# A change to a kernel

A Trainium2 kernel in raw Bass. Each change is traced through the code before it is run; then its result is given, and at the end why.

## The kernel

This version passes the check below. Parts that the changes do not touch are left out, as marked.

~~~python
from contextlib import ExitStack
import concourse.bass as bass
from concourse import mybir
P = 128
ALU = mybir.AluOpType
ACT = mybir.ActivationFunctionType
AX = mybir.AxisListType
F32 = mybir.dt.float32
BF16 = mybir.dt.bfloat16
I32 = mybir.dt.int32
U32 = mybir.dt.uint32
LN_EPS = 1e-5
DEN_EPS = 1e-6
TOP_K = 2
# ... lines 15 to 38 left out
):
    B, T, D = x.shape
    S = ctx_mem.shape[1]
    E = w13.shape[0]
    HEADS = 16
    HD = D // HEADS
    KC = D // P
    TT = T // P
    NT = B * TT
    HC = P // HD
    QH = HC // 2
    UNITS = TT * KC * 2
# ... lines 51 to 60 stand in the diff
        def sem(name):
            return ctx.enter_context(nc.semaphore(name))
        banks = [ctx.enter_context(nc.psum_tensor(f"bank{i}", [P, 512], F32)) for i in range(8)]
        A, BB, C, DD, EE, FF, GG, HH = banks
        def half(bank):
            return bank[:].rearrange("p (a n) -> p a n", a=2)
# ... lines 67 to 70 left out
        wv_sb = sb("wv_sb", [P, KC, D])
# ... lines 72 to 77 stand in the diff
        bv_row = sb("bv_row", [P, D])
# ... lines 79 to 82 left out
        before = sb("before", [P, P], BF16)
        ones_b = sb("ones_b", [P, P], BF16)
        head_mask = sb("head_mask", [P, HC])
# ... lines 86 to 96 stand in the diff
        rstd1 = sb("rstd1", [P, TT])
        z1 = sb("z1", [P, TT, D])
        xn_t = sb("xn_t", [P, KC, T])
        th = sb("th", [P, KC, T])
        gate = sb("gate", [P, KC, T])
        kg = sb("kg", [P, KC, T])
        kg1 = sb("kg1", [P, KC, T])
        ek = sb("ek", [P, KC, T])
        eq = sb("eq", [P, KC, T])
        q1 = sb("q1", [P, KC, T])
        q_t, k_t = q1, kg1
# ... lines 108 to 114 left out
        k_blk = sb("k_blk", [P, KC, HC, S])
# ... lines 116 to 120 left out
        z2 = sb("z2", [P, TT, D])
        z2_t = sb("z2_t", [P, KC, T])
        q2_t = sb("q2_t", [P, KC, T])
        mx = sb("mx", [P, 2, QH])
# ... lines 125 to 132 stand in the diff
        var3 = sb("var3", [P, TT])
        rstd3 = sb("rstd3", [P, TT])
        z3 = sb("z3", [P, TT, D])
# ... lines 136 to 144 left out
        score = sb("score", [P, TT, TOP_K])
        pick = sb("pick", [P, TT, TOP_K, E])
        pick_b = sb("pick_b", [P, TT, E], BF16)
# ... lines 148 to 155 stand in the diff
        cnt = sb("cnt", [P, E])
        tiles_i = sb("tiles_i", [P, E], I32)
        tiles = sb("tiles", [P, E])
        tile_end = sb("tile_end", [P, E])
        coef = sb("coef", [P, E])
        iota_t = sb("iota_t", [1, EXPERT_TILES])
        tile_e = sb("tile_e", [1, EXPERT_TILES])
# ... lines 163 to 185 stand in the diff
            sem(n) for n in ("stats1_s", "mv1_s", "var1_s", "rstd1_s", "z1_s", "z1t_p", "xnt_s"))
        gate_p, k_p, q_p, v_p, sc_p, av_p = (sem(n) for n in ("gate_p", "k_p", "q_p", "v_p", "sc_p", "av_p"))
        th_s, gate_s, kg_s, kg1_s, ek_s, q1_s, qt_s, kt_s, v_s, at_s, den_s, rden_s, x2_s = (
            sem(n) for n in ("th_s", "gate_s", "kg_s", "kg1_s", "ek_s", "q1_s", "qt_s", "kt_s", "v_s", "at_s", "den_s",
                             "rden_s", "x2_s"))
        ctxt_p, k2_p, v2_p, z2t_p, q2_p, s_p, pt_p, o_p, den2_p, y_p = (
# ... lines 192 to 195 left out
        max_s, sub_s, exp_s, pt_s, rec_s, ot_s, xb_s, x3_s = (
            sem(n) for n in ("max_s", "sub_s", "exp_s", "pt_s", "rec_s", "ot_s", "xb_s", "x3_s"))
        stats3_s, mv3_s, var3_s, rstd3_s, z3_s, z3t_p, x3t_s, lgt_p, lgt_s, lg_p, lg_s = (
            sem(n) for n in ("stats3_s", "mv3_s", "var3_s", "rstd3_s", "z3_s", "z3t_p", "x3t_s", "lgt_p", "lgt_s",
                             "lg_p", "lg_s"))
        top_s, topi_s, topf_s, diff_s, ediff_s, esum_s, erec_s, score_s, pick_s, pickb_s, rank_p = (
            sem(n) for n in ("top_s", "topi_s", "topf_s", "diff_s", "ediff_s", "esum_s", "erec_s", "score_s", "pick_s",
                             "pickb_s", "rank_p"))
        posx_s, base_s, posm_s, posf_s, pos_s, xs_s, scattered = (
# ... lines 205 to 221 stand in the diff
        vectors = (ln_g, ln_b, b_qkv[0:D], b_qkv[D:2 * D], b_gate, bq, bk)
# ... lines 223 to 226 left out
        def after(eng, s, count):
            if not isinstance(count, int) or count > 0:
                eng.wait_ge(s, count)
        def apart(eng):
            eng.nop(nofuse=True)
        @block.sync
        def _(sp):
            sp.dma_start(x_all[:, 0:TT, :], x_v[0]).then_inc(x_in, 16)
# ... lines 235 to 267 stand in the diff
                with nc.allow_non_contiguous_dma(reason="channels onto partitions, once"):
                    act.dma_start(cols[:, i, :], v.rearrange("(c p) -> p c", p=P)).then_inc(cols_in, 16)
# ... lines 270 to 275 stand in the diff
                act.wait_ge(z1t_p, b + 1)
# ... lines 277 to 316 left out
            def q2_scale(b):
                act.wait_ge(q2_p, b + 1)
                after(act, s_p, UNITS * b)
                for c in range(KC):
                    i = act.activation(q2_t[:, c, :], half(DD)[:, c, :], ACT.Identity, bias=cols2[:, 2, c:c + 1],
                                       scale=SCALE)
# ... lines 323 to 326 left out
            def p_copy(b, u):
                j, h0 = (u // 2) % 2, (u // 4) * HC + (u % 2) * QH
                act.wait_ge(pt_p, UNITS * b + u + 1)
                if u == 0:
                    after(act, o_p, b)
                bank = (GG, HH)[u % 2]
                act.copy(p_t[:, h0:h0 + QH, j * P:(j + 1) * P],
# ... lines 334 to 352 stand in the diff
                for u in range(UNITS + 1):
                    if has2 and u < UNITS:
                        soft_exp(j, u)
                    if has1 and u == 0:
                        gate_tanh(i)
                    if has1 and u == 1:
                        k2_bias(i)
                    if has1 and u == 3:
                        q_exp(i)
                    if has3 and u == 5:
                        x3_copy(l)
                    if has2 and 1 <= u < UNITS:
                        p_copy(j, u - 1)
                    if has1 and u == 1:
                        k_exp(i)
                    if more1 and u == 6:
                        norm_t(i + 1)
                if has1:
                    z2_copy(i)
                if has3:
# ... lines 373 to 393 stand in the diff
                after(act, eu_s, n - 1)
                act.activation(eth[:, s, :], (C, DD)[s][:, 0:D], ACT.Tanh, scale=0.5).then_inc(eth_s, 1)
            def tile_copy_h(n, s):
                act.wait_ge(eht_p, n + 1)
# ... lines 398 to 408 stand in the diff
            tile_step(0, 0)
            tile_step(1, 1)
            with act.Fori(1, EXPERT_TILES // 2 - 1) as m:
                n = 2 * m
                tile_step(n, 0)
# ... lines 414 to 426 stand in the diff
            g.memset(ident[:], 1.0)
# ... lines 428 to 430 left out
            g.memset(head_mask[:], 1.0)
# ... lines 432 to 438 stand in the diff
            g.iota(iota_t[:], [[1, EXPERT_TILES]], base=0, channel_multiplier=0,
# ... lines 440 to 445 stand in the diff
                g.affine_select(out=causal3[:, d], in_=causal3[:, d], compare_op=ALU.is_ge, fill=0.0, base=0,
                                pattern=[[1, P]], channel_multiplier=-1)
# ... lines 448 to 451 left out
            g.affine_select(out=head_mask[:], in_=head_mask[:], compare_op=ALU.is_ge, fill=0.0, base=0,
                            pattern=[[-HD, HC]], channel_multiplier=1).then_inc(zeroed, 1)
            pool.wait_ge(zeroed, 2)
# ... lines 455 to 461 stand in the diff
            g.tensor_scalar(cols2[:, 1, :], cols[:, BG, :], 0.5, None, ALU.mult).then_inc(cols_ready, 1)
            g.tensor_scalar(cols2[:, 2, :], cols[:, BQ2, :], SCALE, None, ALU.mult).then_inc(cols_ready, 1)
            def rstd(b, mv, mv_s, var, var_s, out_, out_s, twice, readers):
                pool.wait_ge(mv_s, b + 1)
                apart(pool)
                scale, offset = (1.0 + LN_EPS, LN_EPS * LN_EPS) if twice else (1.0, LN_EPS)
# ... lines 468 to 471 left out
            def k_blocks(b, c):
                pool.wait_ge(k2_s, b + 1)
                after(pool, s_p, UNITS * b - UNITS // KC * (KC - 1 - c))
                g.tensor_tensor(k_blk[:, c], k2[:, c:c + 1, :].to_broadcast([P, HC, S]),
                                head_mask[:].rearrange("p (h a) -> p h a", a=1).to_broadcast([P, HC, S]),
                                ALU.mult).then_inc(kblk_s, 1)
            def residual_bias(b):
                pool.wait_ge(x2_s, b + 1)
                pool.wait_ge(z2_s, b + 1)
                x2 = x_all[:, bass.ds(b * TT, TT), :]
# ... lines 482 to 488 stand in the diff
                for j in range(TT):
                    for k in range(TOP_K):
# ... lines 491 to 497 stand in the diff
                if has2:
                    residual_bias(j)
                if has3:
                    rstd(l, mv3, mv3_s, var3, var3_s, rstd3, rstd3_s, False, z3_s)
                if has1:
                    k_blocks(i, 0)
# ... lines 504 to 554 stand in the diff
                for m in range(KC):
# ... lines 556 to 559 left out
            def project_rows(bank, src, w, c0):
                for j in range(TT):
                    for c in range(KC):
                        i = pe.matmul(half(bank)[:, j, :], src[:, c, j * P:(j + 1) * P], w[:, c, c0:c0 + D],
                                      start=(c == 0), stop=(c == KC - 1))
                return i
# ... lines 566 to 600 left out
            def values(b):
# ... lines 602 to 607 stand in the diff
                pe.matmul(A[:, 0:D + 1], at[:, 2, :], v_ext[:, 1, :], start=False, stop=True).then_inc(av_p, 1)
# ... lines 609 to 627 left out
            def q2_proj(b):
                pe.wait_ge(z2t_s, b + 1)
                pe.wait_ge(x2_s, b + 1)
                project(DD, wq_sb, 0, z2_t).then_inc(q2_p, 1)
            def head_scores(b, u):
                c, j, h0 = u // 4, (u // 2) % 2, (u % 2) * QH
                if u == 0:
                    pe.wait_ge(q2t_s, b + 1)
# ... lines 636 to 641 stand in the diff
                pe.wait_ge(exp_s, UNITS * b + u + 1)
                after(pe, pt_s, UNITS * b + u - 1)
                bank = (GG, HH)[u % 2]
# ... lines 645 to 647 left out
            def head_values(b):
                pe.wait_ge(vpad_s, b + 1)
# ... lines 650 to 655 stand in the diff
                    for c in range(KC):
# ... lines 657 to 663 left out
            def out_proj(b):
                pe.wait_ge(ot_s, b + 1)
                project_rows(C, o_t, wo_sb, 0).then_inc(y_p, 1)
            def z3_turn(b):
                pe.wait_ge(z3_s, b + 1)
                turn_tiles(C, z3).then_inc(z3t_p, 1)
# ... lines 670 to 676 stand in the diff
                pe.wait_ge(lgt_s, b + 1)
                apart(pe)
# ... lines 679 to 681 left out
            def ranks(b):
                pe.wait_ge(pickb_s, b + 1)
                pe.wait_ge(lg_s, b + 1)
                pe.matmul(C[:, 0:E], before[:], pick_b[:, 0, :], start=True, stop=True)
                pe.matmul(C[:, E:2 * E], before[:], pick_b[:, 1, :], start=True, stop=False)
# ... lines 687 to 693 stand in the diff
                if has1:
                    ctx_turn(i)
                if has3:
                    head_values(l)
                for u in range(UNITS + 1):
                    if has2 and u < UNITS:
                        head_scores(j, u)
                    if has1 and u == 0:
                        gate_proj(i)
                    if has1 and u == 1:
                        k2_proj(i)
                    if has3 and u == 5:
                        z3_turn(l)
                    if has1 and u == 3:
                        q_proj(i)
                    if has2 and 1 <= u < UNITS:
                        p_turn(j, u - 1)
                    if has1 and u == 1:
                        k_proj(i)
                    if has3 and u == 2:
# ... lines 714 to 719 stand in the diff
                        values(i)
                    if has3 and u == 6:
                        logits_t(l)
                    if more1 and u == 6:
                        z1_turn(i + 1)
                if has3:
                    logits(l)
                if has1:
# ... lines 728 to 752 stand in the diff
                for c in range(KC):
                    i = pe.transpose((A, BB)[s][:, c * P:(c + 1) * P], xe[:, s, c * P:(c + 1) * P], ident[:])
                i.then_inc(xet_p, 1)
            def tile_up(n, s):
                e = nc.tensor.value_load(tab_e[0:1, bass.ds(n, 1)], min_val=0, max_val=E - 1)
                pe.wait_ge(xet_s, n + 1)
                after(pe, eh_s, n - 1)
                for c in range(KC):
                    i = pe.matmul((C, DD)[s][:], xe_t[:, s, c, :], w13_sb[:, bass.ds(e, 1), c, :].squeeze(1),
                                  start=(c == 0), stop=(c == KC - 1))
                i.then_inc(h_p, 1)
            def tile_turn_h(n, s):
# ... lines 765 to 768 left out
                i.then_inc(eht_p, 1)
            def tile_down(n, s):
                e = nc.tensor.value_load(tab_e[0:1, bass.ds(n, 1)], min_val=0, max_val=E - 1)
                pe.wait_ge(eht_s, n + 1)
                after(pe, ey_s, n - 1)
                for c in range(KC):
# ... lines 775 to 791 stand in the diff
                tile_step(n, 0)
# ... lines 793 to 817 stand in the diff
                after(dve, readers, b)
                apart(dve)
# ... lines 820 to 900 left out
            def soft_shift(b, u):
                bank = (EE, FF)[u % 2][:, 0:QH * S].rearrange("p (h s) -> p h s", h=QH)
# ... lines 903 to 970 left out
            def place(b):
                dve.wait_ge(rank_p, b + 1)
                dve.tensor_tensor(posx[:], C[:, 0:TT * E].rearrange("p (j e) -> p j e", j=TT),
                                  base[:].rearrange("p (a e) -> p a e", a=1).to_broadcast([P, TT, E]),
                                  ALU.add).then_inc(posx_s, 1)
                dve.wait_ge(posx_s, b + 1)
                dve.tensor_tensor(base[:], C[:, 2 * E:3 * E], base[:], ALU.add).then_inc(base_s, 1)
                for k in range(TOP_K):
# ... lines 979 to 991 stand in the diff
                if has2:
                    v_place(j)
                for u in range(UNITS):
                    if has2:
                        soft_shift(j, u)
                    if more1 and u == 0:
                        moments1(i + 1)
                    if has1 and u == 1:
                        k_gated(i)
                        k_plus(i)
                    if has3 and u == 2:
                        residual2(l)
                        moments3(l)
                    if u == 3:
                        if more1:
                            norm1(i + 1)
                        if has1:
                            q_elu(i)
                            k_elu(i)
                        if has3:
                            norm3(l)
                        if has1:
# ... lines 1014 to 1019 stand in the diff
                    if has3 and u == 6:
                        logits_copy(l)
                    if has1 and u == 6:
                        norm2(i)
# ... lines 1024 to 1043 stand in the diff
            dve.wait_ge(tab_step, 1)
            dve.tensor_scalar(tiles_i[:], cnt[:], 1.0 / P, 0.5 - 0.5 / P, ALU.mult, ALU.add).then_inc(tab_step, 1)
# ... lines 1046 to 1064 left out
            dve.tensor_reduce(tile_r[:], past_c, AX.X, ALU.add).then_inc(tab_step, 1)
            dve.tensor_scalar(tab_e[:], tile_e[:], float(E - 1), None, ALU.min).then_inc(tab_step, 1)
            dve.wait_ge(tab_step, t0 + 5)
            dve.scalar_tensor_tensor(out=tile_r[:], in0=iota_t[:], scalar=float(P), in1=tile_r[:], op0=ALU.mult,
# ... lines 1069 to 1089 stand in the diff
                dve.scalar_tensor_tensor(out=eu[:, s, :], in0=eth[:, s, :], scalar=1.0, in1=bank[:, 0:D], op0=ALU.add,
                                         op1=ALU.mult).then_inc(eu_s, 1)
                dve.wait_ge(eu_s, n + 1)
                after(dve, eht_p, n - 1)
                dve.scalar_tensor_tensor(out=eh[:, s, :], in0=eu[:, s, :], scalar=0.5, in1=bank[:, D:2 * D],
# ... lines 1095 to 1132 stand in the diff
    from concourse import mybir as _mybir
# ... lines 1134 to 1163 left out
~~~

## The check

Each version is built for the chip and then run in the instruction-level simulator with its race detector on. The run must end, and the outputs must be finite and agree with the reference within bounds. A version can fail by a data race, a semaphore race, a deadlock, NaN or inf, wrong values, a read of memory that it has not written, or a refusal by the build. The simulator fills memory that was never written with NaN and refuses most reads of bytes that still belong to an earlier tile.

## Change 1, to the kernel above

~~~diff
--- before.py
+++ after.py
@@ -51,10 +51,12 @@
     SCALE = float(HD) ** -0.5
     REGION = B * T + P
     IDLE_ROW = E * REGION
+    ROW = D + 1
+    RESULTS = B * T * TOP_K
     EXPERT_TILES = TOP_K * NT + E
     PR = 4
-    rows_in = nc.dram_tensor("rows_in", (IDLE_ROW + P, D), F32, kind="Internal").ap()
-    rows_out = nc.dram_tensor("rows_out", (EXPERT_TILES * P, D), F32, kind="Internal").ap()
+    rows_in = nc.dram_tensor("rows_in", (IDLE_ROW + P, ROW), F32, kind="Internal").ap()
+    rows_out = nc.dram_tensor("rows_out", (RESULTS, D), F32, kind="Internal").ap()
     with ExitStack() as ctx:
         def sb(name, shape, dt=F32):
             return ctx.enter_context(nc.sbuf_tensor(name, shape, dt))
@@ -72,6 +74,9 @@
         wo_sb = sb("wo_sb", [P, KC, D])
         router_sb = sb("router_sb", [P, KC, E])
         w13_sb = sb("w13_sb", [P, E, KC, 2 * D])
+        w2_sb = sb("w2_sb", [P, E, KC, D])
+        w13s_sb = sb("w13s_sb", [P, KC, 2 * D])
+        w2s_sb = sb("w2s_sb", [P, KC, D])
         cols = sb("cols", [P, 8, KC])
         G_, B_, BQ, BK, BG, BQ2, BK2 = range(7)
         cols2 = sb("cols2", [P, 4, KC])
@@ -86,11 +91,8 @@
         pair_ones = sb("pair_ones", [S, 2, 2 * HD])
         minus_half = sb("minus_half", [P, TT])
         iota_e = sb("iota_e", [P, E])
-        zeros = sb("zeros", [P, D])
+        pad_rows = sb("pad_rows", [P, ROW])
         x_all = sb("x_all", [P, NT, D])
-        x3n_t = sb("x3n_t", [P, KC, B * T])
-        pos_f = sb("pos_f", [P, NT, TOP_K])
-        pos_all = sb("pos_all", [P, NT, TOP_K], I32)
         stats1 = sb("stats1", [P, TT, 6])
         mv1 = sb("mv1", [P, TT, 2])
         var1 = sb("var1", [P, TT])
@@ -125,8 +127,6 @@
         pr = sb("pr", [P, PR, QH, S])
         p_full = sb("p_full", [P, HEADS, T])
         p_t = p_full[0:S]
-        assert E * KC * D <= HEADS * T
-        w2_sb = p_full[:].rearrange("p h t -> p (h t)")[:, 0:E * KC * D].rearrange("p (e c n) -> p e c n", e=E, c=KC)
         o_t = sb("o_t", [P, KC, T])
         stats3 = sb("stats3", [P, TT, 6])
         mv3 = sb("mv3", [P, TT, 2])
@@ -148,8 +148,13 @@
         base = sb("base", [P, E])
         posx = sb("posx", [P, TT, E])
         posm = sb("posm", [P, TT, TOP_K, E])
+        pos_f = sb("pos_f", [P, TT, TOP_K])
         pos_cur = sb("pos_cur", [P, TT, TOP_K], I32)
-        xs = sb("xs", [P, TT, TOP_K, D])
+        xs = sb("xs", [P, TT, TOP_K, ROW])
+        dest = sb("dest", [P, TT, TOP_K])
+        x3n_t = sb("x3n_t", [P, KC, T])
+        sth = sb("sth", [P, KC, T])
+        sh = sb("sh", [P, KC, T])
         iota_p = sb("iota_p", [P, 1])
         ebase = sb("ebase", [P, E])
         pad_i = sb("pad_i", [P, E], I32)
@@ -163,23 +168,20 @@
         tile_r = sb("tile_r", [1, EXPERT_TILES])
         tab_e = sb("tab_e", [1, EXPERT_TILES], I32)
         tab_r = sb("tab_r", [1, EXPERT_TILES], I32)
-        assert EXPERT_TILES * E <= 2 * KC * T and KC * 3 * D <= KC * HC * S
+        assert 2 * EXPERT_TILES * E <= PR * QH * S
         pr_flat = pr[:].rearrange("p a h s -> p (a h s)")
         past, past_c = (pr_flat[0:1, k * EXPERT_TILES * E:(k + 1) * EXPERT_TILES * E]
                         .rearrange("p (n e) -> p n e", e=E) for k in range(2))
-        assert NT * TOP_K * (E - 1) <= KC * T and 2 * EXPERT_TILES * E + NT * TOP_K <= PR * QH * S
-        beyond, beyond_c = (t[:].rearrange("p c t -> p (c t)")[:, 0:NT * TOP_K * (E - 1)]
-                            .rearrange("p (n e) -> p n e", e=E - 1) for t in (ek, q1))
-        moved = pr_flat[:, 2 * EXPERT_TILES * E:2 * EXPERT_TILES * E + NT * TOP_K]
-        k_blk_flat = k_blk[:].rearrange("p c h s -> p (c h s)")
-        w13s_sb = k_blk_flat[:, 0:KC * 2 * D].rearrange("p (c n) -> p c n", c=KC)
-        w2s_sb = k_blk_flat[:, KC * 2 * D:KC * 3 * D].rearrange("p (c n) -> p c n", c=KC)
-        xe, xe_t, eth, eu, eh, eh_t, ey = (t[:] for t in (z1, xn_t, th, gate, kg, kg1, ek))
+        xe = sb("xe", [P, 2, ROW])
+        dest_all = sb("dest_all", [P, EXPERT_TILES])
+        dest_i = sb("dest_i", [P, 2], I32)
+        xe_t, eth, eu, eh, eh_t, ey = (t[:] for t in (xn_t, th, gate, kg, kg1, ek))
         xe_t = xe_t.rearrange("p s (c t) -> p s c t", c=KC)
         eh_t = eh_t.rearrange("p s (c t) -> p s c t", c=KC)
-        sth, su, sh, sum1, sum2, fin = (t[:] for t in (eq, q1, q_t, k_t, z2, z3))
-        got = xs[:].rearrange("p j k d -> p (j k) d")
-        pos_now = sb("pos_now", [P, TT, TOP_K], I32)
+        GOT = 4
+        assert B % GOT == 0 and GOT * TT * TOP_K * D <= HEADS * T
+        got = p_full[:].rearrange("p h t -> p (h t)")[:, 0:GOT * TT * TOP_K * D].rearrange(
+            "p (g j k d) -> p g j k d", g=GOT, j=TT, k=TOP_K)
         x_in, ctx_in, w_in, cols_in, exp_w_in = (sem(n) for n in ("x_in", "ctx_in", "w_in", "cols_in", "exp_w_in"))
         cols_ready, const, zeroed = sem("cols_ready"), sem("const"), sem("zeroed")
         stats1_s, mv1_s, var1_s, rstd1_s, z1_s, z1t_p, xnt_s = (
@@ -205,17 +207,20 @@
             sem(n) for n in ("posx_s", "base_s", "posm_s", "posf_s", "pos_s", "xs_s", "scattered"))
         base0_s, vones_s, padi_s, padded, idle_in, tab_step, tab_s = (
             sem(n) for n in ("base0_s", "vones_s", "padi_s", "padded", "idle_in", "tab_step", "tab_s"))
-        moved_s = sem("moved_s")
         shared_in, w2_in = sem("shared_in"), sem("w2_in")
         xe_in = [sem("xe_in0"), sem("xe_in1")]
-        xet_p, xet_s, h_p, eth_s, eu_s, eh_s, eht_p, eht_s, ey_p, ey_s, ey_out = (
+        ey_out = [sem("ey_out0"), sem("ey_out1")]
+        xet_p, xet_s, h_p, eth_s, eu_s, eh_s, eht_p, eht_s, ey_p, ey_s, dest_s = (
             sem(n) for n in ("xet_p", "xet_s", "h_p", "eth_s", "eu_s", "eh_s", "eht_p", "eht_s", "ey_p", "ey_s",
-                             "ey_out"))
-        a_p, b_p, sth_s, su_s, sh_s, sy_p, posn_s, got_s, sum1_s, sum2_s, fin_s, fin_out = (
-            sem(n) for n in ("a_p", "b_p", "sth_s", "su_s", "sh_s", "sy_p", "posn_s", "got_s", "sum1_s", "sum2_s",
-                             "fin_s", "fin_out"))
+                             "dest_s"))
+        a_p, b_p, sth_s, su_s, sh_s, sy_p, x4_s = (
+            sem(n) for n in ("a_p", "b_p", "sth_s", "su_s", "sh_s", "sy_p", "x4_s"))
+        xdest_s, dstep_s, sum1_s, fin_s, fin_out, dest0_s = (
+            sem(n) for n in ("xdest_s", "dstep_s", "sum1_s", "fin_s", "fin_out", "dest0_s"))
+        got_in = [sem(f"got_in{k}") for k in range(GOT)]
         x_v = x.rearrange("b (j p) d -> b p j d", p=P)
         out_v = out.rearrange("b (j p) d -> b p j d", p=P)
+        got_v = rows_out.rearrange("(b j p k) d -> b p j k d", j=TT, p=P, k=TOP_K)
         weights = ((wg_sb, w_gate), (wqkv_sb, w_qkv), (wk_sb, wk_t), (wv_sb, wv_t), (wq_sb, wq_t), (wo_sb, wo_t),
                    (router_sb, router_t))
         shared_weights = ((w13s_sb, w13s), (w2s_sb, w2s))
@@ -235,33 +240,36 @@
             sp.dma_start(ctx_sb[:], ctx_mem[0]).then_inc(ctx_in, 16)
             for dst, src in weights:
                 sp.dma_start(dst[:], src.rearrange("(c p) n -> p c n", p=P)).then_inc(w_in, 16)
+            for dst, src in shared_weights:
+                sp.dma_start(dst[:], src.rearrange("(c p) n -> p c n", p=P)).then_inc(shared_in, 16)
             with sp.Fori(1, B) as b:
                 sp.wait_ge(x_in, 16 * b)
                 sp.dma_start(x_all[:, bass.ds(b * TT, TT), :], x_v[bass.ds(b, 1)].squeeze(0)).then_inc(x_in, 16)
                 sp.wait_ge(ctxt_p, b)
                 sp.dma_start(ctx_sb[:], ctx_mem[bass.ds(b, 1)].squeeze(0)).then_inc(ctx_in, 16)
-            sp.wait_ge(o_p, B)
-            sp.dma_start(w2_sb, w2.rearrange("e (c p) n -> p e c n", p=P)).then_inc(w2_in, 16)
-            sp.wait_ge(s_p, UNITS * B)
-            for dst, src in shared_weights:
-                sp.dma_start(dst, src.rearrange("(c p) n -> p c n", p=P)).then_inc(shared_in, 16)
             sp.wait_ge(scattered, 16 * B * TT * TOP_K)
             sp.wait_ge(padded, 16 * E)
             sp.wait_ge(idle_in, 16)
             sp.wait_ge(tab_s, 1)
             def load_tile(n, s):
                 row = nc.sync.value_load(tab_r[0:1, bass.ds(n, 1)], min_val=0, max_val=IDLE_ROW)
-                after(sp, xet_p, n - 1)
+                after(sp, xet_s, n - 1)
                 sp.dma_start(xe[:, s, :], rows_in[bass.ds(row, P), :]).then_inc(xe_in[s], 16)
             load_tile(0, 0)
             load_tile(1, 1)
             with sp.Fori(1, EXPERT_TILES // 2) as m:
                 load_tile(2 * m, 0)
                 load_tile(2 * m + 1, 1)
-            with sp.Fori(0, B) as b:
-                sp.wait_ge(fin_s, b + 1)
-                sp.dma_start(out_v[bass.ds(b, 1)].squeeze(0), fin).then_inc(fin_out, 16)
-            sp.wait_ge(fin_out, 16 * B)
+            sp.wait_ge(ey_out[0], 8 * EXPERT_TILES)
+            sp.wait_ge(ey_out[1], 8 * EXPERT_TILES)
+            def load_got(b, k):
+                after(sp, fin_s, b - GOT + 1)
+                sp.dma_start(got[:, k], got_v[bass.ds(b, 1)].squeeze(0)).then_inc(got_in[k], 16)
+            for b in range(GOT):
+                load_got(b, b)
+            with sp.Fori(1, B // GOT) as m:
+                for k in range(GOT):
+                    load_got(GOT * m + k, k)
         @block.scalar
         def _(act):
             for i, v in enumerate(vectors):
@@ -270,6 +278,7 @@
             for dst, v in rows:
                 act.dma_start(dst[:], v.rearrange("(a d) -> a d", a=1).to_broadcast([P, D])).then_inc(cols_in, 16)
             act.dma_start(w13_sb[:], w13.rearrange("e (c p) n -> p e c n", p=P)).then_inc(exp_w_in, 16)
+            act.dma_start(w2_sb[:], w2.rearrange("e (c p) n -> p e c n", p=P)).then_inc(exp_w_in, 16)
             act.wait_ge(cols_in, N_COLS)
             act.wait_ge(cols_ready, 4)
             def norm_t(b):
@@ -334,19 +343,24 @@
                          bank[0:S, :].rearrange("s (h t) -> s h t", h=QH)).then_inc(pt_s, 1)
             def x3_copy(b):
                 act.wait_ge(z3t_p, b + 1)
-                act.copy(x3n_t[:, :, bass.ds(b * T, T)], half(C)).then_inc(x3t_s, 1)
+                after(act, b_p, b)
+                act.copy(x3n_t[:], half(C)).then_inc(x3t_s, 1)
             def scale_rows(b):
                 act.wait_ge(score_s, b + 1)
                 after(act, scattered, 16 * TT * TOP_K * b)
                 for j in range(TT):
                     for k in range(TOP_K):
-                        i = act.activation(xs[:, j, k, :], z3[:, j, :], ACT.Copy, scale=score[:, j, k:k + 1])
+                        i = act.activation(xs[:, j, k, 0:D], z3[:, j, :], ACT.Copy, scale=score[:, j, k:k + 1])
                 i.then_inc(xs_s, 1)
+            def shared_tanh(b):
+                act.wait_ge(a_p, b + 1)
+                after(act, sh_s, b)
+                act.activation(sth[:], half(EE), ACT.Tanh, scale=0.5).then_inc(sth_s, 1)
             def router_exp(b):
                 act.wait_ge(diff_s, b + 1)
                 after(act, score_s, b)
                 act.activation(ediff[:], diff[:], ACT.Exp).then_inc(ediff_s, 1)
-            def turn(i, has1, has2, has3, more1):
+            def turn(i, has1, has2, has3, more1, has4=True):
                 j, l = i - 1, i - 2
                 if has1:
                     ctx_copy(i)
@@ -373,21 +387,25 @@
                     router_exp(l)
                 if has2:
                     p_copy(j, UNITS - 1)
+                if has3:
+                    shared_tanh(l)
                 if has1:
                     q2_scale(i)
                 if has3:
                     scale_rows(l)
             norm_t(0)
-            for i in range(3):
-                turn(i, True, i >= 1, i >= 2, True)
-            with act.Fori(3, B - 1) as i:
+            for i in range(4):
+                turn(i, True, i >= 1, i >= 2, True, i >= 3)
+            with act.Fori(4, B - 1) as i:
                 turn(i, True, True, True, True)
             turn(B - 1, True, True, True, False)
             turn(B, False, True, True, False)
             turn(B + 1, False, False, True, False)
+            turn(B + 2, False, False, False, False)
             def tile_copy_x(n, s):
                 act.wait_ge(xet_p, n + 1)
                 after(act, h_p, n - 1)
+                act.copy(dest_all[:, bass.ds(n, 1)], xe[:, s, D:D + 1])
                 act.copy(xe_t[:, s], (A, BB)[s][:, 0:D].rearrange("p (c t) -> p c t", c=KC)).then_inc(xet_s, 1)
             def tile_tanh(n, s):
                 act.wait_ge(h_p, n + 1)
@@ -398,11 +416,11 @@
                 after(act, ey_p, n - 1)
                 act.copy(eh_t[:, s], (EE, FF)[s][:, 0:D].rearrange("p (c t) -> p c t", c=KC)).then_inc(eht_s, 1)
             def tile_step(n, s, ahead2=True, ahead1=True):
+                if ahead1:
+                    tile_tanh(n + 1, 1 - s)
                 if ahead2:
                     tile_copy_x(n + 2, s)
                 tile_copy_h(n, s)
-                if ahead1:
-                    tile_tanh(n + 1, 1 - s)
             tile_copy_x(0, 0)
             tile_copy_x(1, 1)
             tile_tanh(0, 0)
@@ -414,13 +432,10 @@
                 tile_step(n + 1, 1)
             tile_step(EXPERT_TILES - 2, 0, ahead2=False)
             tile_step(EXPERT_TILES - 1, 1, ahead2=False, ahead1=False)
-            def shared_tanh(b):
-                act.wait_ge(a_p, b + 1)
-                after(act, su_s, b)
-                act.activation(sth, half(A), ACT.Tanh, scale=0.5).then_inc(sth_s, 1)
-            shared_tanh(0)
-            with act.Fori(1, B) as b:
-                shared_tanh(b)
+            with act.Fori(0, B) as b:
+                act.wait_ge(fin_s, b + 1)
+                act.dma_start(out_v[bass.ds(b, 1)].squeeze(0), x_all[:, bass.ds(b * TT, TT), :]).then_inc(fin_out, 16)
+            act.wait_ge(fin_out, 16 * B)
         @block.gpsimd
         def _(pool):
             g = nc.gpsimd
@@ -432,7 +447,9 @@
             g.memset(pair_ones[:], 0.0)
             g.memset(minus_half[:], -0.5)
             g.memset(v_pad[:], 0.0)
-            g.memset(zeros[:], 0.0)
+            g.memset(pad_rows[:], 0.0)
+            g.iota(dest[:], [[P * TOP_K, TT], [1, TOP_K]], base=0, channel_multiplier=TOP_K,
+                   allow_small_or_imprecise_dtypes=True)
             g.iota(iota_e[:], [[1, E]], base=0, channel_multiplier=0, allow_small_or_imprecise_dtypes=True)
             g.iota(ebase[:], [[REGION, E]], base=0, channel_multiplier=0, allow_small_or_imprecise_dtypes=True)
             g.iota(iota_p[:], [[0, 1]], base=0, channel_multiplier=1, allow_small_or_imprecise_dtypes=True)
@@ -440,6 +457,8 @@
                    allow_small_or_imprecise_dtypes=True)
             g.memset(v_ext[:, :, D:D + 1], 1.0).then_inc(zeroed, 1)
             pool.wait_ge(zeroed, 1)
+            g.iota(pad_rows[:, D:ROW], [[0, 1]], base=RESULTS, channel_multiplier=1,
+                   allow_small_or_imprecise_dtypes=True)
             g.affine_select(out=ident[:], in_=ident[:], compare_op=ALU.is_equal, fill=0.0, base=0,
                             pattern=[[-1, P]], channel_multiplier=1)
             for d in (0, 2):
@@ -455,7 +474,7 @@
             g.affine_select(out=head_mask[:], in_=head_mask[:], compare_op=ALU.is_ge, fill=0.0, base=HD - 1,
                             pattern=[[HD, HC]], channel_multiplier=-1).then_inc(const, 1)
             pool.wait_ge(const, 1)
-            g.dma_start(rows_in[IDLE_ROW:IDLE_ROW + P, :], zeros[:]).then_inc(idle_in, 16)
+            g.dma_start(rows_in[IDLE_ROW:IDLE_ROW + P, :], pad_rows[:]).then_inc(idle_in, 16)
             pool.wait_ge(cols_in, N_COLS)
             g.memset(cols2[:, 3, :], 0.5).then_inc(cols_ready, 1)
             g.tensor_scalar(cols2[:, 0, :], cols[:, BQ, :], 1.0, None, ALU.add).then_inc(cols_ready, 1)
@@ -482,7 +501,16 @@
                 g.tensor_tensor(x2, x2,
                                 bo_row[:].rearrange("p (a d) -> p a d", a=1).to_broadcast([P, TT, D]),
                                 ALU.add).then_inc(xb_s, 1)
+            def mark_rows(b):
+                after(pool, scattered, 16 * TT * TOP_K * b)
+                after(pool, dstep_s, b)
+                apart(pool)
+                g.tensor_copy(xs[:, :, :, D:ROW].squeeze(3), dest[:]).then_inc(xdest_s, 1)
+                pool.wait_ge(xdest_s, b + 1)
+                apart(pool)
+                g.tensor_scalar(dest[:], dest[:], float(T * TOP_K), None, ALU.add).then_inc(dstep_s, 1)
             def scatter(b):
+                pool.wait_ge(xdest_s, b + 1)
                 pool.wait_ge(xs_s, b + 1)
                 pool.wait_ge(pos_s, b + 1)
                 apart(pool)
@@ -491,7 +519,7 @@
                         g.indirect_dma_start(
                             out=rows_in[:], out_offset=bass.IndirectOffsetOnAxis(ap=pos_cur[:, j, k:k + 1], axis=0),
                             in_=xs[:, j, k, :], in_offset=None).then_inc(scattered, 16)
-            def turn(i, has1, has2, has3, more1):
+            def turn(i, has1, has2, has3, more1, has4=True):
                 j, l = i - 1, i - 2
                 if more1:
                     rstd(i + 1, mv1, mv1_s, var1, var1_s, rstd1, rstd1_s, True, z1_s)
@@ -504,51 +532,38 @@
                     rstd(i, mv2, mv2_s, var2, var2_s, rstd2, rstd2_s, False, z2_s)
                     k_blocks(i, 1)
                 if has3:
+                    mark_rows(l)
                     scatter(l)
             rstd(0, mv1, mv1_s, var1, var1_s, rstd1, rstd1_s, True, z1_s)
-            for i in range(3):
-                turn(i, True, i >= 1, i >= 2, True)
-            with pool.Fori(3, B - 1) as i:
+            for i in range(4):
+                turn(i, True, i >= 1, i >= 2, True, i >= 3)
+            with pool.Fori(4, B - 1) as i:
                 turn(i, True, True, True, True)
             turn(B - 1, True, True, True, False)
             turn(B, False, True, True, False)
             turn(B + 1, False, False, True, False)
+            turn(B + 2, False, False, False, False)
             pool.wait_ge(padi_s, 1)
             for e in range(E):
                 g.indirect_dma_start(out=rows_in[:], out_offset=bass.IndirectOffsetOnAxis(ap=pad_i[:, e:e + 1], axis=0),
-                                     in_=zeros[:], in_offset=None).then_inc(padded, 16)
+                                     in_=pad_rows[:], in_offset=None).then_inc(padded, 16)
             def store_tile(n, s):
+                pool.wait_ge(xet_s, n + 1)
+                after(pool, ey_out[s], (n - s) * 8)
+                apart(pool)
+                g.tensor_copy(dest_i[:, s:s + 1], dest_all[:, bass.ds(n, 1)]).then_inc(dest_s, 1)
+                pool.wait_ge(dest_s, n + 1)
                 pool.wait_ge(ey_s, n + 1)
-                after(pool, ey_out, 16 * n)
-                g.dma_start(rows_out[bass.ds(n * P, P), :], ey[:, s, :]).then_inc(ey_out, 16)
+                apart(pool)
+                g.indirect_dma_start(out=rows_out[:],
+                                     out_offset=bass.IndirectOffsetOnAxis(ap=dest_i[:, s:s + 1], axis=0),
+                                     in_=ey[:, s, :], in_offset=None,
+                                     bounds_check=RESULTS - 1, oob_is_err=False).then_inc(ey_out[s], 16)
             store_tile(0, 0)
             store_tile(1, 1)
             with pool.Fori(1, EXPERT_TILES // 2) as m:
                 store_tile(2 * m, 0)
                 store_tile(2 * m + 1, 1)
-            pool.wait_ge(ey_out, 16 * EXPERT_TILES)
-            pool.wait_ge(moved_s, 4)
-            def gather(b):
-                after(pool, got_s, 16 * TT * TOP_K * b)
-                g.tensor_copy(pos_now[:], pos_all[:, bass.ds(b * TT, TT), :]).then_inc(posn_s, 1)
-                pool.wait_ge(posn_s, b + 1)
-                after(pool, sum1_s, b)
-                apart(pool)
-                for j in range(TT):
-                    for k in range(TOP_K):
-                        g.indirect_dma_start(
-                            out=got[:, j * TOP_K + k, :], out_offset=None, in_=rows_out[:],
-                            in_offset=bass.IndirectOffsetOnAxis(ap=pos_now[:, j, k:k + 1], axis=0),
-                        ).then_inc(got_s, 16)
-                pool.wait_ge(got_s, 16 * TT * TOP_K * (b + 1))
-                g_v = got.rearrange("p (j k) d -> p j k d", k=TOP_K)
-                g.tensor_tensor(sum1, g_v[:, :, 0, :], g_v[:, :, 1, :], ALU.add).then_inc(sum1_s, 1)
-                pool.wait_ge(sum1_s, b + 1)
-                after(pool, fin_s, b)
-                g.tensor_tensor(sum2, sum1, x_all[:, bass.ds(b * TT, TT), :], ALU.add).then_inc(sum2_s, 1)
-            gather(0)
-            with pool.Fori(1, B) as b:
-                gather(b)
         @block.tensor
         def _(pe):
             def project(bank, w, c0, src, n=T):
@@ -602,6 +617,7 @@
                 pe.wait_ge(at_s, b + 1)
                 pe.wait_ge(v_s, b + 1)
                 pe.wait_ge(kg_s, b + 1)
+                after(pe, x4_s, b - 2)
                 pe.wait_ge(q1_s, b + 1)
                 pe.matmul(DD[:, 0:D + 1], at[:, 0, :], v_ext[:, 0, :], start=True, stop=True)
                 pe.matmul(A[:, 0:D + 1], at[:, 1, :], v_ext[:, 0, :], start=True, stop=False)
@@ -636,6 +652,8 @@
                 if u % 4 == 0:
                     pe.wait_ge(kblk_s, KC * b + c + 1)
                 after(pe, sub_s, UNITS * b + u - 1)
+                if u < 2:
+                    after(pe, (su_s, sh_s)[u], b - 1)
                 pe.matmul((EE, FF)[u % 2][:, 0:QH * S], q2_t[:, c, j * P:(j + 1) * P],
                           k_blk[:, c, h0:h0 + QH, :], start=True, stop=True).then_inc(s_p, 1)
             def p_turn(b, u):
@@ -650,6 +668,8 @@
                 pe.wait_ge(pt_s, UNITS * (b + 1))
                 if not isinstance(b, int) or b + 2 <= B:
                     pe.wait_ge(q2t_s, b + 2 if not isinstance(b, int) else min(b + 2, B))
+                if isinstance(b, int):
+                    after(pe, x4_s, b - 1)
                 for bank, w, done in ((DD, pair_ones, den2_p), (C, None, o_p)):
                     if w is None:
                         after(pe, base_s, b)
@@ -670,7 +690,7 @@
             def logits_t(b):
                 pe.wait_ge(x3t_s, b + 1)
                 for c in range(KC):
-                    i = pe.matmul(C[0:E, 0:T], router_sb[:, c, :], x3n_t[:, c, bass.ds(b * T, T)],
+                    i = pe.matmul(C[0:E, 0:T], router_sb[:, c, :], x3n_t[:, c, :],
                                   start=(c == 0), stop=(c == KC - 1))
                 i.then_inc(lgt_p, 1)
             def logits(b):
@@ -687,7 +707,21 @@
                 pe.matmul(C[:, E:2 * E], ones_b[:], pick_b[:, 0, :], start=False, stop=True)
                 pe.matmul(C[:, 2 * E:3 * E], ones_b[:], pick_b[:, 0, :], start=True, stop=False)
                 pe.matmul(C[:, 2 * E:3 * E], ones_b[:], pick_b[:, 1, :], start=False, stop=True).then_inc(rank_p, 1)
-            def turn(i, has1, has2, has3, more1):
+            def shared_up(b, bank, w0, done):
+                pe.wait_ge(x3t_s, b + 1)
+                pe.wait_ge(sub_s, UNITS * (b + 2) if not isinstance(b, int) else UNITS * min(b + 2, B))
+                for m in range(KC):
+                    for c in range(KC):
+                        i = pe.matmul(half(bank)[:, m, :], w13s_sb[:, c, w0 + m * P:w0 + (m + 1) * P],
+                                      x3n_t[:, c, :], start=(c == 0), stop=(c == KC - 1))
+                i.then_inc(done, 1)
+            def shared_down(b):
+                pe.wait_ge(sh_s, b + 1)
+                pe.wait_ge(kg_s, b + 4 if not isinstance(b, int) else min(b + 4, B))
+                if isinstance(b, int):
+                    pe.wait_ge(rec_s, min(b + 2, B))
+                project_rows(DD, sh, w2s_sb, 0).then_inc(sy_p, 1)
+            def turn(i, has1, has2, has3, more1, has4=True):
                 j, l = i - 1, i - 2
                 if has2:
                     v2_proj(j)
@@ -714,6 +748,8 @@
                         out_proj(l)
                     if has1 and u == 3:
                         v_proj(i)
+                    if has4 and u == 4:
+                        shared_down(i - 3)
                     if has1 and u == 4:
                         scores(i)
                     if has1 and u == 5:
@@ -728,25 +764,28 @@
                     z2_turn(i)
                 if has2:
                     p_turn(j, UNITS - 1)
+                if has3:
+                    shared_up(l, EE, 0, a_p)
                 if has1:
                     q2_proj(i)
                 if has3:
+                    shared_up(l, FF, D, b_p)
                     ranks(l)
             pe.wait_ge(const, 1)
             pe.wait_ge(w_in, 16 * len(weights))
             z1_turn(0)
-            for i in range(3):
-                turn(i, True, i >= 1, i >= 2, True)
-            with pe.Fori(3, B - 1) as i:
+            for i in range(4):
+                turn(i, True, i >= 1, i >= 2, True, i >= 3)
+            with pe.Fori(4, B - 1) as i:
                 turn(i, True, True, True, True)
             turn(B - 1, True, True, True, False)
             turn(B, False, True, True, False)
             turn(B + 1, False, False, True, False)
-            pe.wait_ge(exp_w_in, 16)
-            pe.wait_ge(w2_in, 16)
+            turn(B + 2, False, False, False, False)
+            pe.wait_ge(exp_w_in, 32)
             pe.wait_ge(tab_s, 1)
             pe.wait_ge(base_s, B)
-            pe.wait_ge(x3_s, B)
+            pe.wait_ge(x4_s, B)
             def tile_turn_x(n, s):
                 pe.wait_ge(xe_in[s], (n - s) * 8 + 16)
                 after(pe, xet_s, n - 1)
@@ -775,17 +814,18 @@
                     i = pe.matmul((GG, HH)[s][:, 0:D], eh_t[:, s, c, :], w2_sb[:, bass.ds(e, 1), c, :].squeeze(1),
                                   start=(c == 0), stop=(c == KC - 1))
                 i.then_inc(ey_p, 1)
-            def tile_step(n, s, ahead2=True, ahead1=True):
+            def tile_step(n, s, ahead2=True, ahead1=True, behind=True):
+                if ahead1:
+                    tile_up(n + 1, 1 - s)
                 if ahead2:
                     tile_turn_x(n + 2, s)
+                if behind:
+                    tile_down(n - 1, 1 - s)
                 tile_turn_h(n, s)
-                if ahead1:
-                    tile_up(n + 1, 1 - s)
-                tile_down(n, s)
             tile_turn_x(0, 0)
             tile_turn_x(1, 1)
             tile_up(0, 0)
-            tile_step(0, 0)
+            tile_step(0, 0, behind=False)
             tile_step(1, 1)
             with pe.Fori(1, EXPERT_TILES // 2 - 1) as m:
                 n = 2 * m
@@ -793,25 +833,7 @@
                 tile_step(n + 1, 1)
             tile_step(EXPERT_TILES - 2, 0, ahead2=False)
             tile_step(EXPERT_TILES - 1, 1, ahead2=False, ahead1=False)
-            pe.wait_ge(shared_in, 32)
-            pe.wait_ge(xet_s, EXPERT_TILES)
-            def shared_up(b):
-                after(pe, sh_s, b)
-                for bank, w0, done in ((A, 0, a_p), (BB, D, b_p)):
-                    for m in range(KC):
-                        for c in range(KC):
-                            i = pe.matmul(half(bank)[:, m, :], w13s_sb[:, c, w0 + m * P:w0 + (m + 1) * P],
-                                          x3n_t[:, c, bass.ds(b * T, T)], start=(c == 0), stop=(c == KC - 1))
-                    i.then_inc(done, 1)
-            def shared_down(b):
-                pe.wait_ge(sh_s, b + 1)
-                after(pe, fin_s, b)
-                project_rows(C, sh, w2s_sb, 0).then_inc(sy_p, 1)
-            shared_up(0)
-            shared_down(0)
-            with pe.Fori(1, B) as b:
-                shared_up(b)
-                shared_down(b)
+            tile_down(EXPERT_TILES - 1, 1)
         @block.vector
         def _(dve):
             def moments(b, stats, stats_s, mv, mv_s, readers):
@@ -979,13 +1001,26 @@
                     i = dve.tensor_tensor(posm[:, :, k, :], pick[:, :, k, :], posx[:], ALU.mult)
                 i.then_inc(posm_s, 1)
                 dve.wait_ge(posm_s, b + 1)
-                pos_b = pos_f[:, bass.ds(b * TT, TT), :]
-                dve.tensor_reduce(pos_b, posm[:], AX.X, ALU.add).then_inc(posf_s, 1)
+                dve.tensor_reduce(pos_f[:], posm[:], AX.X, ALU.add).then_inc(posf_s, 1)
                 dve.wait_ge(posf_s, b + 1)
                 after(dve, scattered, 16 * TT * TOP_K * b)
                 apart(dve)
-                dve.tensor_copy(pos_cur[:], pos_b).then_inc(pos_s, 1)
-            def turn(i, has1, has2, has3, more1):
+                dve.tensor_copy(pos_cur[:], pos_f[:]).then_inc(pos_s, 1)
+            def shared_gate(b):
+                dve.wait_ge(sth_s, b + 1)
+                dve.scalar_tensor_tensor(out=sth[:], in0=sth[:], scalar=1.0, in1=half(EE), op0=ALU.add,
+                                         op1=ALU.mult).then_inc(su_s, 1)
+            def shared_mult(b):
+                dve.wait_ge(su_s, b + 1)
+                dve.wait_ge(b_p, b + 1)
+                after(dve, sy_p, b)
+                dve.scalar_tensor_tensor(out=sh[:], in0=sth[:], scalar=0.5, in1=half(FF), op0=ALU.mult,
+                                         op1=ALU.mult).then_inc(sh_s, 1)
+            def residual3(b):
+                dve.wait_ge(sy_p, b + 1)
+                x3 = x_all[:, bass.ds(b * TT, TT), :]
+                dve.tensor_tensor(x3, half(DD), x3, ALU.add).then_inc(x4_s, 1)
+            def turn(i, has1, has2, has3, more1, has4=True):
                 j, l = i - 1, i - 2
                 if has3:
                     soft_divide(l)
@@ -1014,6 +1049,8 @@
                             v_bias(i)
                     if has1 and u == 4:
                         mask(i)
+                    if has4 and u == 4:
+                        residual3(i - 3)
                     if has1 and u == 5:
                         residual1(i)
                         moments2(i)
@@ -1024,20 +1061,23 @@
                 if has3:
                     choose(l)
                     score_rows(l)
+                    shared_gate(l)
                     place(l)
+                    shared_mult(l)
             dve.wait_ge(const, 1)
             dve.wait_ge(cols_in, N_COLS)
             dve.tensor_copy(base[:], ebase[:]).then_inc(base0_s, 1)
             dve.wait_ge(base0_s, 1)
             moments1(0)
             norm1(0)
-            for i in range(3):
-                turn(i, True, i >= 1, i >= 2, True)
-            with dve.Fori(3, B - 1) as i:
+            for i in range(4):
+                turn(i, True, i >= 1, i >= 2, True, i >= 3)
+            with dve.Fori(4, B - 1) as i:
                 turn(i, True, True, True, True)
             turn(B - 1, True, True, True, False)
             turn(B, False, True, True, False)
             turn(B + 1, False, False, True, False)
+            turn(B + 2, False, False, False, False)
             dve.wait_ge(base_s, B)
             dve.tensor_scalar(pad_i[:], base[:], iota_p[:, 0:1], None, ALU.add).then_inc(padi_s, 1)
             dve.tensor_tensor(cnt[:], base[:], ebase[:], ALU.subtract).then_inc(tab_step, 1)
@@ -1069,21 +1109,6 @@
                                      op1=ALU.add).then_inc(tab_step, 1)
             dve.wait_ge(tab_step, t0 + 6)
             dve.tensor_scalar(tab_r[:], tile_r[:], float(IDLE_ROW), None, ALU.min).then_inc(tab_s, 1)
-            n_pos = NT * TOP_K
-            pos_flat = pos_f[:].rearrange("p n k -> p (n k)")
-            pos_wide = pos_flat.rearrange("p (n a) -> p n a", a=1).to_broadcast([P, n_pos, E - 1])
-            dve.tensor_tensor(beyond, pos_wide,
-                              ebase[:, 1:E].rearrange("p (a e) -> p a e", a=1).to_broadcast([P, n_pos, E - 1]),
-                              ALU.is_ge).then_inc(moved_s, 1)
-            dve.wait_ge(moved_s, 1)
-            dve.tensor_tensor(beyond_c, beyond,
-                              coef[:, 0:E - 1].rearrange("p (a e) -> p a e", a=1).to_broadcast([P, n_pos, E - 1]),
-                              ALU.mult).then_inc(moved_s, 1)
-            dve.wait_ge(moved_s, 2)
-            dve.tensor_reduce(moved, beyond_c, AX.X, ALU.add).then_inc(moved_s, 1)
-            dve.wait_ge(moved_s, 3)
-            dve.tensor_tensor(pos_all[:].rearrange("p n k -> p (n k)"), pos_flat, moved,
-                              ALU.subtract).then_inc(moved_s, 1)
             def tile_silu(n, s):
                 bank = (C, DD)[s]
                 dve.wait_ge(eth_s, n + 1)
@@ -1095,38 +1120,37 @@
                                          op0=ALU.mult, op1=ALU.mult).then_inc(eh_s, 1)
             def tile_copy_y(n, s):
                 dve.wait_ge(ey_p, n + 1)
-                after(dve, ey_out, 16 * (n - 1))
+                after(dve, ey_out[s], (n - s) * 8)
                 dve.tensor_copy(ey[:, s, :], (GG, HH)[s][:, 0:D]).then_inc(ey_s, 1)
             dve.wait_ge(kt_s, B)
             dve.wait_ge(h_p, 1)
             tile_silu(0, 0)
+            tile_silu(1, 1)
             def tile_pair(n):
+                tile_copy_y(n - 1, 1)
                 tile_silu(n + 1, 1)
                 tile_copy_y(n, 0)
                 tile_silu(n + 2, 0)
-                tile_copy_y(n + 1, 1)
-            tile_pair(0)
+            tile_copy_y(0, 0)
+            tile_silu(2, 0)
             with dve.Fori(1, EXPERT_TILES // 2 - 1) as m:
                 tile_pair(2 * m)
+            tile_copy_y(EXPERT_TILES - 3, 1)
             tile_silu(EXPERT_TILES - 1, 1)
             tile_copy_y(EXPERT_TILES - 2, 0)
             tile_copy_y(EXPERT_TILES - 1, 1)
-            def shared_expert(b):
-                dve.wait_ge(sth_s, b + 1)
-                dve.scalar_tensor_tensor(out=su, in0=sth, scalar=1.0, in1=half(A), op0=ALU.add,
-                                         op1=ALU.mult).then_inc(su_s, 1)
-                dve.wait_ge(su_s, b + 1)
-                dve.wait_ge(b_p, b + 1)
-                after(dve, sy_p, b)
-                dve.scalar_tensor_tensor(out=sh, in0=su, scalar=0.5, in1=half(BB), op0=ALU.mult,
-                                         op1=ALU.mult).then_inc(sh_s, 1)
-                dve.wait_ge(sy_p, b + 1)
-                dve.wait_ge(sum2_s, b + 1)
-                after(dve, fin_out, 16 * b)
-                dve.tensor_tensor(fin, half(C), sum2, ALU.add).then_inc(fin_s, 1)
-            shared_expert(0)
-            with dve.Fori(1, B) as b:
-                shared_expert(b)
+            def add_got(b, k):
+                dve.wait_ge(got_in[k], (b - k) * (16 // GOT) + 16)
+                x4 = x_all[:, bass.ds(b * TT, TT), :]
+                apart(dve)
+                dve.tensor_tensor(x4, got[:, k, :, 0, :], x4, ALU.add).then_inc(sum1_s, 1)
+                dve.wait_ge(sum1_s, b + 1)
+                dve.tensor_tensor(x4, got[:, k, :, 1, :], x4, ALU.add).then_inc(fin_s, 1)
+            for b in range(GOT):
+                add_got(b, b)
+            with dve.Fori(1, B // GOT) as m:
+                for k in range(GOT):
+                    add_got(GOT * m + k, k)
 def kernel(**inputs):
     import numpy as _np
     import concourse.bacc as _bacc
~~~

### Trace

**1. Hunks in order.**
- DRAM: `rows_in` widens to `ROW = D + 1`; `rows_out` shrinks to `RESULTS` rows.
- SBUF: `w2_sb`, `w13s_sb`, `w2s_sb`, `xe` get own tensors; new `pad_rows`, `dest`, `sth`, `sh`, `dest_all`, `dest_i`; `x3n_t`, `pos_f` become per batch; `got` aliases `p_full`.
- Semaphores: `ey_out[2]`, `got_in[4]`, `dest_s`, `x4_s`, `xdest_s`, `dstep_s`.
- SP: shared weights load early on `shared_in`; `load_tile` waits `xet_s`; `load_got`.
- ACT: `w2` on `exp_w_in`; `x3_copy`; `shared_tanh`; `dest_all` copy; output DMA.
- Pool: `dest` iota, `mark_rows`, indirect `store_tile`.
- PE: `shared_up` (EE, FF) and `shared_down` (DD) move into `turn`; `shared_in` wait removed; tile order changed.
- DVE: `shared_gate`, `shared_mult`, `residual3`, `add_got`; tile order changed.

**2. Sizes.** `half(bank)` gives two halves of 256, and `xe[:, s]` with two slots aliased `z1` of shape [P, TT, D]. So D = T = 256, KC = TT = 2, HD = 16, HC = 8, QH = 4, UNITS = 8. The `got` assert reads 4·2·2·256 = 4096 ≤ 16·256 = 4096 and holds. B, E and S are not printed, so no SBUF total can be formed. `x3n_t` drops from KC·B·T to KC·T floats, which offsets some or all of the new weight tensors.

**3. Who orders the shared-weight load before its first read?** SP now issues, right after the `weights` loop:
`sp.dma_start(dst[:], src.rearrange(...)).then_inc(shared_in, 16)` for `w13s_sb` and `w2s_sb`.
The removed PE block carried `pe.wait_ge(shared_in, 32)` and `pe.wait_ge(xet_s, EXPERT_TILES)`. No added line waits on `shared_in`. The PE prologue is printed in full: `pe.wait_ge(const, 1)`, `pe.wait_ge(w_in, 16 * len(weights))`, `z1_turn(0)`. The new `shared_up` waits only on `x3t_s` and `sub_s`; `shared_down` waits on `sh_s`, `kg_s`, `rec_s`. The first read of `w13s_sb` is `shared_up(0, EE, 0, a_p)` in turn 2; the first read of `w2s_sb` is `shared_down(0)` in turn 3.

**4. Does another chain close step 3?**
- `w_in` reaching 112 counts the seven earlier DMAs only. The shared loads are issued after them on another semaphore.
- PE does depend on `x_in` and `ctx_in` for b = 1, 2, whose DMAs SP issues after the shared loads. The Trainium skill, "DMA: Bandwidth & Descriptors", states that completion is not FIFO per issuing engine and that the ordering an author has is the DMA's own completion semaphore. The same page notes that an engine's semaphore write lands after that engine's earlier writes, so the bytes are probably in place in practice; it still directs the author to wait on the first DMA's semaphore rather than rely on a shared queue.
- SP itself never waits on `shared_in`: its block is printed from the first `dma_start` to `load_got`.
- An omitted line could only hold a wait from the old code, where `shared_in` rose after `sp.wait_ge(s_p, UNITS * B)`. Such a wait on another engine early in the kernel would have deadlocked the passing version, so none orders turn 2.

The DMA write of `w13s_sb` and the matmul read in turn 2 have no semaphore edge between them: a data race on SBUF, present on every schedule.

**5. Setup on Pool, earlier in time.** `g.iota(pad_rows[:, D:ROW], ...)` follows `pool.wait_ge(zeroed, 1)`, which covers `memset(pad_rows)`. The idle DMA follows `pool.wait_ge(const, 1)`, raised by a later Pool instruction. `dest` is written by iota before `zeroed`. Its value is j·256 + 2p + k, plus 512 per batch, which matches `(b j p k)` in `got_v`.

**6. Banks EE and FF in the turns.** `shared_up(l)` waits `sub_s ≥ 8(l+2)`: for l = 0 that is 16, all `soft_shift` of batch 1. Whether `soft_exp` reads the bank or `pr` is in omitted lines. The next turn's `head_scores(j, 0)` waits `su_s ≥ j − 1`. In turn 3, j = 2, so `su_s ≥ 1` is `shared_gate(0)`, the last EE reader; u = 1 waits `sh_s ≥ 1`, the last FF reader. In turn B+1, `shared_up(B-1)` is preceded by `logits(B-1)`, which waits on DVE's `logits_copy(B-1)`, later than `shared_mult(B-2)`. These close.

**7. Bank DD.** `shared_down(i-3)` at u = 4 waits `kg_s ≥ i+1`, raised by DVE after `soft_divide(l)` at the head of the same turn. `values(i)` waits `x4_s ≥ i − 2`: turn 3 gives 1, `residual3(0)`. In tail turns, `head_values(B-2)` waits `x4_s ≥ B−3`, raised by `residual3(B-4)` in turn B−1, and `shared_down(B-3)` waits `rec_s ≥ B−1`. In turn B+2, DVE's loop still runs u = 4 and calls `residual3(B-1)`, so `x4_s` reaches B. `mask(i)` precedes `residual3` on DVE while `scores(i)` follows `shared_down` on PE; `shared_down` needs only `kg_s` and `sh_s`, so no cycle forms.

**8. `x3n_t`, `sth`, `sh`, `xs`.** `x3_copy(b)` waits `b_p ≥ b`, after `logits_t(b-1)` and both `shared_up`. `shared_tanh(b)` waits `sh_s ≥ b`; `shared_mult(b)` waits `sy_p ≥ b`. `mark_rows(b)` waits `scattered ≥ 64b` before writing column D, and `scatter` waits `xdest_s ≥ b+1`. ACT writes only `0:D`.

**9. Expert tiles.** `tile_copy_x` copies `xe[:, s, D]` after `xet_p`, and `xet_s` rises on the later ACT copy. `load_tile(n)` waits `xet_s ≥ n−1`, so for n = 2 slot 0 is free. `store_tile(2, 0)` waits `ey_out[0] ≥ 16`, the store of tile 0; each slot ends at 8·EXPERT_TILES. PE step 0: up(1), turn_x(2), turn_h(0) needing `eh_s ≥ 1`. Step 1: up(2) needs `xet_s ≥ 3`; ACT step 0 gives tanh(1), copy_x(2), both reachable. DVE runs silu 0, 1, copy_y 0, silu 2; `down(0)` comes in PE step 1 after up(2), which needs from DVE `eh_s ≥ 1` only. `eth_s ≥ 3` comes in ACT step 1. The pipeline advances. Pad rows carry indices ≥ RESULTS and are dropped by `bounds_check`.

**10. Tail.** `got_in[k]` waits (b−k)·4 + 16: b = 4, k = 0 gives 32. `load_got(4, 0)` waits `fin_s ≥ 1`. ACT issues the B output DMAs on one `fin_out` with only the full total waited, from distinct `x_all` rows. `w2_sb` is covered by `exp_w_in ≥ 32`.

**11. Weighing.** The counts in steps 5 to 10 close. The dropped `shared_in` wait leaves the read of `w13s_sb` in turn 2 unordered against its DMA on every schedule, and it is met before the tile phase. A space refusal cannot be shown from the printed sizes. The forecast is a data race on `w13s_sb`.

Verdict before the run: it fails with a data race (chance of passing: 10 in 100).

### Result

The version passed the check.

## Why change 1 passed

A near version failed with a data race:

~~~text
RaceCondition: Single-core race (core 0)
WRITE(rows_out) without proper synchronization with prior op WRITE(rows_out) that updates ey_out1 to 544, but this WRITE only waited on ey_out1 >= 528. Both are SDMA packets (numbered per (queue, engine) ring, over the whole run, in the order their producers registered them): prior is packet #140 on SWDGE queue 0 (qPoolDynamic) engine 0; current is packet #141 on SWDGE queue 0 (qPoolDynamic) engine 0: same ring (engine 0), but no packet from #140 up to (not including) #141 carries DMB or WB, and a bit on the later packet itself orders nothing before it. Remedy: DMB or WB on the earlier packet  [cut]
[cut]
~~~

From that version to this one:

~~~diff
--- before.py
+++ after.py
@@ -53,9 +53,9 @@
     IDLE_ROW = E * REGION
     ROW = D + 1
-    SPARE_ROW = B * T * TOP_K
+    RESULTS = B * T * TOP_K
     EXPERT_TILES = TOP_K * NT + E
     PR = 4
     rows_in = nc.dram_tensor("rows_in", (IDLE_ROW + P, ROW), F32, kind="Internal").ap()
-    rows_out = nc.dram_tensor("rows_out", (SPARE_ROW + P, D), F32, kind="Internal").ap()
+    rows_out = nc.dram_tensor("rows_out", (RESULTS, D), F32, kind="Internal").ap()
     with ExitStack() as ctx:
         def sb(name, shape, dt=F32):
@@ -221,5 +221,5 @@
         x_v = x.rearrange("b (j p) d -> b p j d", p=P)
         out_v = out.rearrange("b (j p) d -> b p j d", p=P)
-        got_v = rows_out[0:SPARE_ROW, :].rearrange("(b j p k) d -> b p j k d", j=TT, p=P, k=TOP_K)
+        got_v = rows_out.rearrange("(b j p k) d -> b p j k d", j=TT, p=P, k=TOP_K)
         weights = ((wg_sb, w_gate), (wqkv_sb, w_qkv), (wk_sb, wk_t), (wv_sb, wv_t), (wq_sb, wq_t), (wo_sb, wo_t),
                    (router_sb, router_t))
@@ -458,5 +458,5 @@
             g.memset(v_ext[:, :, D:D + 1], 1.0).then_inc(zeroed, 1)
             pool.wait_ge(zeroed, 1)
-            g.iota(pad_rows[:, D:ROW], [[0, 1]], base=SPARE_ROW, channel_multiplier=1,
+            g.iota(pad_rows[:, D:ROW], [[0, 1]], base=RESULTS, channel_multiplier=1,
                    allow_small_or_imprecise_dtypes=True)
             g.affine_select(out=ident[:], in_=ident[:], compare_op=ALU.is_equal, fill=0.0, base=0,
@@ -558,5 +558,6 @@
                 g.indirect_dma_start(out=rows_out[:],
                                      out_offset=bass.IndirectOffsetOnAxis(ap=dest_i[:, s:s + 1], axis=0),
-                                     in_=ey[:, s, :], in_offset=None).then_inc(ey_out[s], 16)
+                                     in_=ey[:, s, :], in_offset=None,
+                                     bounds_check=RESULTS - 1, oob_is_err=False).then_inc(ey_out[s], 16)
             store_tile(0, 0)
             store_tile(1, 1)
~~~

The fragile access is the indirect store in `store_tile`. Padding rows carry `base=RESULTS, channel_multiplier=1`, so the padding rows of different tiles carry the same indices. `after(pool, ey_out[s], (n - s) * 8)` orders a store only behind its own slot.

The near version had spare rows in `rows_out` and really wrote them. 544 = 34·16 is the 34th slot-1 store, tile 67, whose own wait was 66·8 = 528. The later write is likely tile 68 on slot 0, which inherits only that 528. The message gives the rule: ring position alone does not order two writes on one ring without DMB or WB, and in the near version the later one had not waited for the earlier one's count. Here `bounds_check=RESULTS - 1, oob_is_err=False` discards those indices, and each real `dest` value is unique.

The dropped `shared_in` wait is likely covered by `x_in`. SP issues batch 1's 128-partition `x_all` load after the shared weights. The Trainium skill, "DMA: Bandwidth & Descriptors", states that such a transfer uses all 16 engines and that each engine's increment lands after its earlier writes. `shared_up(0)` waits for `sub_s` ≥ 16, downstream of batch 1. The consumer's `x_in` wait is left out. No version isolating this was run, and the chip was not run.

The trace in hindsight. Step 4 went wrong: "no semaphore edge between them: a data race on SBUF, present on every schedule". It cited the rule that an engine's increment lands after that engine's earlier writes, then dismissed it without counting engines. The skill's non-FIFO example is a later DMA on one engine. Its "same queue is not a substitute" advice concerns going without a completion wait, whereas here a later DMA's full completion is waited on.

The printed code shows 128 partitions outermost in both `"(c p) n -> p c n"` and `x_v`. So `x_in` ≥ 32 collects an increment from all 16 engines behind the weight writes. Step 4 had already noted that PE depends on that load, and step 11 repeated the error.

Step 9 named `bounds_check` correctly but never asked whether stores of the two slots share rows. Step 7's "`shared_down` needs only `kg_s` and `sh_s`" leaves out the `rec_s` wait that the unrolled turns 3 and B−1 also make; its conclusion stands, since the version ran without deadlock. The counts in steps 2 and 5 to 10 hold on recount.

To carry over. When a wait on a load's semaphore is removed, check whether the reader lies downstream of the full completion count of a later DMA from the same queue that uses all 16 engines before calling a race. When scatters alternate between per-slot semaphores, check that rows shared across slots, such as padding targets, are never written, or that the later store waits for the other slot's completion count.
